# Re-timing the second and third ternary weight loads and their mean steps within the expert loop

A Trainium2 kernel in raw Bass, reviewed for correctness before it was run.

## The reference

~~~python
import numpy as np
import jax
import jax.numpy as jnp
def _softmax(x, axis=-1):
    return jax.nn.softmax(x, axis=axis)
def _gelu(x):
    return jax.nn.gelu(x, approximate=True)
def _silu(x):
    return jax.nn.silu(x)
def _sigmoid(x):
    return jax.nn.sigmoid(x)
def _layernorm(x, axis=-1, eps=1e-05):
    m = jnp.mean(x, axis=axis, keepdims=True)
    v = jnp.var(x, axis=axis, keepdims=True)
    return (x - m) / jnp.sqrt(v + eps)
def _scatter_add(tgt, idx, src, axis=0):
    return tgt.at[idx].add(src)
def _segment_sum(src, seg, n):
    return jax.ops.segment_sum(src, seg, n)
kernel_name = 'mk_xattn_ffn_d2_seqx_r8_4470fd'
def setup_inputs(seed: int=0):
    np.random.seed(seed)
    _w = jnp.asarray
    def _rec_inputs():
        import jax
        import jax.numpy as jnp
        _rk = jax.random.key(seed)
        x = 7.22e-05 + 1 * jax.random.normal(jax.random.fold_in(_rk, 1), (8, 100, 256), jnp.float32)
        _lenS = 100 - jax.random.randint(jax.random.fold_in(_rk, 7), (8,), 0, max(1, 100 // 4) + 1, jnp.int32)
        _lenS2 = 1444 - jax.random.randint(jax.random.fold_in(_rk, 8), (8,), 0, max(1, 1444 // 4) + 1, jnp.int32)
        _ctx_512P = jax.random.normal(jax.random.fold_in(_rk, 11), (8, 16, 64), jnp.float32)
        _ctx_512c = jax.random.dirichlet(jax.random.fold_in(_rk, 511), 0.3 * jnp.ones((16,), jnp.float32), (8, 1444))
        _ctx_512t = jnp.einsum('bsk,bkd->bsd', _ctx_512c, _ctx_512P)
        _ctx_512t = _ctx_512t * jax.lax.rsqrt(jnp.mean(jnp.square(_ctx_512t)) + 1e-12) * 0.953939
        ctx_512 = -0.000514642 + 1.00011 * (_ctx_512t + 0.3 * jax.random.normal(jax.random.fold_in(_rk, 611), (8, 1444, 64), jnp.float32))
        return (x, ctx_512)
    x, ctx_512 = _rec_inputs()
    def _L0_xattn_setup():
        import jax, jax.numpy as jnp
        import numpy as np
        B, S, H, NH, L = (2, 256, 256, 16, 64)
        HD = H // NH
        key = jax.random.key(seed)
        k1, k2, k3, k4, k5 = jax.random.split(key, 5)
        scale = 0.02
        return {'q': jax.random.normal(k1, (B, S, H), dtype=jnp.float32), 'latent_kv': jax.random.normal(k2, (B, S, L), dtype=jnp.float32), 'Wq': jax.random.normal(k3, (H, H), dtype=jnp.float32) * scale, 'Wkv_expand': jax.random.normal(k4, (2 * H, L), dtype=jnp.float32) * scale, 'Wout': jax.random.normal(k5, (H, H), dtype=jnp.float32) * scale}
    _L0_xattn_all = _L0_xattn_setup()
    _L0_xattn_in = {k: v for k, v in _L0_xattn_all.items() if k in ('Wq', 'Wkv_expand', 'Wout')}
    del _L0_xattn_all
    def _L0_ffn_setup():
        import jax, jax.numpy as jnp
        import numpy as np
        E, H, I = (8, 256, 512)
        TOP_K = 1
        B, S = (1, 256)
        key = jax.random.key(seed)
        ks = jax.random.split(key, 7)
        std = 0.02
        return {'hidden_states': jax.random.normal(ks[0], (B, S, H), dtype=jnp.float32), 'router_w': jax.random.normal(ks[1], (E, H), dtype=jnp.float32) * std, 'gate_up_proj': jax.random.normal(ks[2], (E, H, 2 * I), dtype=jnp.float32) * std, 'down_proj': jax.random.normal(ks[3], (E, I, H), dtype=jnp.float32) * std, 'shared_gate_w': jax.random.normal(ks[4], (H, I), dtype=jnp.float32) * std, 'shared_up_w': jax.random.normal(ks[5], (H, I), dtype=jnp.float32) * std, 'shared_down_w': jax.random.normal(ks[6], (I, H), dtype=jnp.float32) * std}
    _L0_ffn_all = _L0_ffn_setup()
    _L0_ffn_in = {k: v for k, v in _L0_ffn_all.items() if k in ('router_w', 'gate_up_proj', 'down_proj', 'shared_gate_w', 'shared_up_w', 'shared_down_w')}
    del _L0_ffn_all
    def _L1_xattn_setup():
        import jax, jax.numpy as jnp
        import numpy as np
        B, S, L = (2, 128, 128)
        DIM_Q, H, K, D_C, D_CQ, R = (256, 16, 128, 64, 192, 64)
        def _rope_tables(length, dim):
            inv = 1.0 / 10000.0 ** (jnp.arange(0, dim, 2, dtype=jnp.float32) / dim)
            f = jnp.arange(length, dtype=jnp.float32)[:, None] * inv[None, :]
            sin = jnp.repeat(jnp.sin(f), 2, axis=-1)
            cos = jnp.repeat(jnp.cos(f), 2, axis=-1)
            return (sin, cos)
        def _rotate_half(x):
            half = x.shape[-1] // 2
            return jnp.concatenate([-x[..., half:], x[..., :half]], axis=-1)
        def _apply_rope(x, sin, cos):
            return x * cos + _rotate_half(x) * sin
        key = jax.random.key(seed)
        ks = jax.random.split(key, 8)
        return {'hidden_q': jax.random.normal(ks[0], (B, S, DIM_Q), jnp.float32), 'kv_c': jax.random.normal(ks[1], (B, L, D_C), jnp.float32), 'Wq': jax.random.normal(ks[2], (H * K, DIM_Q), jnp.float32) / np.sqrt(DIM_Q).astype(np.float32), 'w_kc_q': jax.random.normal(ks[3], (H, K, D_CQ), jnp.float32) / np.sqrt(K).astype(np.float32), 'w_kc_kv': jax.random.normal(ks[4], (H, K, D_C), jnp.float32) / np.sqrt(K).astype(np.float32), 'W_qr': jax.random.normal(ks[5], (H, D_CQ, R), jnp.float32) / np.float32(np.sqrt(D_CQ) * np.sqrt(R)), 'W_kr': jax.random.normal(ks[6], (H, D_C, R), jnp.float32) / np.sqrt(D_C).astype(np.float32), 'Wo': jax.random.normal(ks[7], (DIM_Q, H * K), jnp.float32) / np.sqrt(H * K).astype(np.float32)}
    _L1_xattn_all = _L1_xattn_setup()
    _L1_xattn_in = {k: v for k, v in _L1_xattn_all.items() if k in ('Wq', 'w_kc_q', 'w_kc_kv', 'W_qr', 'W_kr', 'Wo')}
    del _L1_xattn_all
    def _L1_ffn_setup():
        import jax, jax.numpy as jnp
        import numpy as np
        EPS = 1e-05
        RMS_EPS = 1e-06
        def activation_quant(x, num_bits=8):
            qn = -2 ** (num_bits - 1)
            qp = 2 ** (num_bits - 1) - 1
            xf = x.astype(jnp.float32)
            s = qp / jnp.clip(jnp.max(jnp.abs(xf), axis=-1, keepdims=True), EPS, None)
            return (jnp.clip(jnp.round(xf * s), qn, qp) / s).astype(x.dtype)
        def weight_quant(w):
            wf = w.astype(jnp.float32)
            s = 1.0 / jnp.clip(jnp.mean(jnp.abs(wf)), EPS, None)
            return (jnp.clip(jnp.round(wf * s), -1.0, 1.0) / s).astype(w.dtype)
        def bit_linear(x, w):
            qx = x + jax.lax.stop_gradient(activation_quant(x) - x)
            qw = w + jax.lax.stop_gradient(weight_quant(w) - w)
            return jnp.einsum('bsh,oh->bso', qx, qw)
        def rms_norm(x, weight, eps=RMS_EPS):
            xf = x.astype(jnp.float32)
            var = jnp.mean(xf * xf, axis=-1, keepdims=True)
            return weight * (xf * jax.lax.rsqrt(var + eps)).astype(x.dtype)
        key = jax.random.key(seed)
        k1, k2, k3, k4 = jax.random.split(key, 4)
        B, S, H, I = (2, 256, 256, 1024)
        scale = 1.0 / np.sqrt(H)
        return {'x': jax.random.normal(k1, (B, S, H), dtype=jnp.float32), 'w_gate': jax.random.normal(k2, (I, H), dtype=jnp.float32) * scale, 'w_up': jax.random.normal(k3, (I, H), dtype=jnp.float32) * scale, 'w_down': jax.random.normal(k4, (H, I), dtype=jnp.float32) * (1.0 / np.sqrt(I)), 'ln_weight': jnp.ones((I,), dtype=jnp.float32)}
    _L1_ffn_all = _L1_ffn_setup()
    _L1_ffn_in = {k: v for k, v in _L1_ffn_all.items() if k in ('w_gate', 'w_up', 'w_down', 'ln_weight')}
    del _L1_ffn_all
    return {'x': x, 'ctx_512': ctx_512, 'L0_xattn_Wq': _L0_xattn_in['Wq'], 'L0_xattn_Wkv_expand': _L0_xattn_in['Wkv_expand'], 'L0_xattn_Wout': _L0_xattn_in['Wout'], 'L0_ffn_router_w': _L0_ffn_in['router_w'], 'L0_ffn_gate_up_proj': _L0_ffn_in['gate_up_proj'], 'L0_ffn_down_proj': _L0_ffn_in['down_proj'], 'L0_ffn_shared_gate_w': _L0_ffn_in['shared_gate_w'], 'L0_ffn_shared_up_w': _L0_ffn_in['shared_up_w'], 'L0_ffn_shared_down_w': _L0_ffn_in['shared_down_w'], 'L1_xattn_Wq': _L1_xattn_in['Wq'], 'L1_xattn_w_kc_q': _L1_xattn_in['w_kc_q'], 'L1_xattn_w_kc_kv': _L1_xattn_in['w_kc_kv'], 'L1_xattn_W_qr': _L1_xattn_in['W_qr'], 'L1_xattn_W_kr': _L1_xattn_in['W_kr'], 'L1_xattn_Wo': _L1_xattn_in['Wo'], 'L1_ffn_w_gate': _L1_ffn_in['w_gate'], 'L1_ffn_w_up': _L1_ffn_in['w_up'], 'L1_ffn_w_down': _L1_ffn_in['w_down'], 'L1_ffn_ln_weight': _L1_ffn_in['ln_weight']}
def reference(x, ctx_512, L0_xattn_Wq, L0_xattn_Wkv_expand, L0_xattn_Wout, L0_ffn_router_w, L0_ffn_gate_up_proj, L0_ffn_down_proj, L0_ffn_shared_gate_w, L0_ffn_shared_up_w, L0_ffn_shared_down_w, L1_xattn_Wq, L1_xattn_w_kc_q, L1_xattn_w_kc_kv, L1_xattn_W_qr, L1_xattn_W_kr, L1_xattn_Wo, L1_ffn_w_gate, L1_ffn_w_up, L1_ffn_w_down, L1_ffn_ln_weight):
    import jax
    import jax.numpy as jnp
    def _L0_xattn_ref(q, latent_kv, Wq, Wkv_expand, Wout):
        import jax, jax.numpy as jnp
        import numpy as np
        B, S, H, NH, L = (2, 256, 256, 16, 64)
        HD = H // NH
        b, sq, _ = q.shape
        sk = latent_kv.shape[1]
        qp = q @ Wq.T
        kv = latent_kv @ Wkv_expand.T
        k, v = jnp.split(kv, 2, axis=-1)
        qh = qp.reshape(b, sq, NH, HD).transpose(0, 2, 1, 3)
        kh = k.reshape(b, sk, NH, HD).transpose(0, 2, 1, 3)
        vh = v.reshape(b, sk, NH, HD).transpose(0, 2, 1, 3)
        inv_sqrt_d = 1.0 / jnp.sqrt(jnp.float32(HD))
        scores = jnp.einsum('bhqd,bhkd->bhqk', qh, kh) * inv_sqrt_d
        causal = jnp.tril(jnp.ones((sq, sk), dtype=bool))
        scores = jnp.where(causal, scores, jnp.finfo(scores.dtype).min)
        attn = jax.nn.softmax(scores, axis=-1)
        out = jnp.einsum('bhqk,bhkd->bhqd', attn, vh)
        out = out.transpose(0, 2, 1, 3).reshape(b, sq, H)
        return out @ Wout.T
    def _L0_ffn_ref(hidden_states, router_w, gate_up_proj, down_proj, shared_gate_w, shared_up_w, shared_down_w):
        import jax, jax.numpy as jnp
        import numpy as np
        E, H, I = (8, 256, 512)
        TOP_K = 1
        B, S = (1, 256)
        orig_shape = hidden_states.shape
        x = hidden_states.reshape(-1, H)
        T = x.shape[0]
        logits = x @ router_w.T
        top_vals, top_idx = jax.lax.top_k(logits, TOP_K)
        scores = jnp.full_like(logits, -jnp.inf)
        scores = scores.at[jnp.arange(T)[:, None], top_idx].set(top_vals)
        scores = jax.nn.sigmoid(scores.astype(jnp.float32)).astype(logits.dtype)
        xr = x[None, :, :] * scores.T[:, :, None]
        gate_up = jnp.einsum('eth,ehf->etf', xr, gate_up_proj)
        gate, up = jnp.split(gate_up, 2, axis=-1)
        routed = jnp.einsum('etf,efh->eth', up * jax.nn.silu(gate), down_proj)
        routed_sum = routed.sum(axis=0)
        shared = jax.nn.silu(x @ shared_gate_w) * (x @ shared_up_w) @ shared_down_w
        return (shared + routed_sum).reshape(orig_shape)
    def _L1_xattn_ref(hidden_q, kv_c, Wq, w_kc_q, w_kc_kv, W_qr, W_kr, Wo):
        import jax, jax.numpy as jnp
        import numpy as np
        B, S, L = (2, 128, 128)
        DIM_Q, H, K, D_C, D_CQ, R = (256, 16, 128, 64, 192, 64)
        def _rope_tables(length, dim):
            inv = 1.0 / 10000.0 ** (jnp.arange(0, dim, 2, dtype=jnp.float32) / dim)
            f = jnp.arange(length, dtype=jnp.float32)[:, None] * inv[None, :]
            sin = jnp.repeat(jnp.sin(f), 2, axis=-1)
            cos = jnp.repeat(jnp.cos(f), 2, axis=-1)
            return (sin, cos)
        def _rotate_half(x):
            half = x.shape[-1] // 2
            return jnp.concatenate([-x[..., half:], x[..., :half]], axis=-1)
        def _apply_rope(x, sin, cos):
            return x * cos + _rotate_half(x) * sin
        Bv, Sv, _ = hidden_q.shape
        _, Lv, _ = kv_c.shape
        q_hk = (hidden_q @ Wq.T).reshape(Bv, Sv, H, K)
        q_big = jnp.einsum('bshk,hkq->bshq', q_hk, w_kc_q)
        sin_q, cos_q = _rope_tables(Sv, D_CQ)
        q_big = _apply_rope(q_big, sin_q[None, :, None, :], cos_q[None, :, None, :])
        sin_k, cos_k = _rope_tables(Lv, D_C)
        kv_r = _apply_rope(kv_c, sin_k[None], cos_k[None])
        q_r = jnp.einsum('bshq,hqr->bhsr', q_big, W_qr)
        k_r = jnp.einsum('bld,hdr->bhlr', kv_r, W_kr)
        scores = jnp.einsum('bhsr,bhlr->bhsl', q_r, k_r)
        attn = jax.nn.softmax(scores, axis=-1)
        ctx_c = jnp.einsum('bhsl,bld->bhsd', attn, kv_r)
        ctx_lat = jnp.einsum('bhsd,hkd->bhsk', ctx_c, w_kc_kv)
        ctx = ctx_lat.transpose(0, 2, 1, 3).reshape(Bv, Sv, H * K)
        return ctx @ Wo.T
    def _L1_ffn_ref(x, w_gate, w_up, w_down, ln_weight):
        import jax, jax.numpy as jnp
        import numpy as np
        EPS = 1e-05
        RMS_EPS = 1e-06
        def activation_quant(x, num_bits=8):
            qn = -2 ** (num_bits - 1)
            qp = 2 ** (num_bits - 1) - 1
            xf = x.astype(jnp.float32)
            s = qp / jnp.clip(jnp.max(jnp.abs(xf), axis=-1, keepdims=True), EPS, None)
            return (jnp.clip(jnp.round(xf * s), qn, qp) / s).astype(x.dtype)
        def weight_quant(w):
            wf = w.astype(jnp.float32)
            s = 1.0 / jnp.clip(jnp.mean(jnp.abs(wf)), EPS, None)
            return (jnp.clip(jnp.round(wf * s), -1.0, 1.0) / s).astype(w.dtype)
        def bit_linear(x, w):
            qx = x + jax.lax.stop_gradient(activation_quant(x) - x)
            qw = w + jax.lax.stop_gradient(weight_quant(w) - w)
            return jnp.einsum('bsh,oh->bso', qx, qw)
        def rms_norm(x, weight, eps=RMS_EPS):
            xf = x.astype(jnp.float32)
            var = jnp.mean(xf * xf, axis=-1, keepdims=True)
            return weight * (xf * jax.lax.rsqrt(var + eps)).astype(x.dtype)
        h = jax.nn.silu(bit_linear(x, w_gate)) * bit_linear(x, w_up)
        h = rms_norm(h, ln_weight)
        return bit_linear(h, w_down)
    x = x + _L0_xattn_ref(_layernorm(x, axis=-1), ctx_512, L0_xattn_Wq, L0_xattn_Wkv_expand, L0_xattn_Wout)
    x = x + _L0_ffn_ref(_layernorm(x, axis=-1), L0_ffn_router_w, L0_ffn_gate_up_proj, L0_ffn_down_proj, L0_ffn_shared_gate_w, L0_ffn_shared_up_w, L0_ffn_shared_down_w)
    x = x + _L1_xattn_ref(_layernorm(x, axis=-1), ctx_512, L1_xattn_Wq, L1_xattn_w_kc_q, L1_xattn_w_kc_kv, L1_xattn_W_qr, L1_xattn_W_kr, L1_xattn_Wo)
    x = x + _L1_ffn_ref(_layernorm(x, axis=-1), L1_ffn_w_gate, L1_ffn_w_up, L1_ffn_w_down, L1_ffn_ln_weight)
    return x
_drawn_inputs = setup_inputs
def setup_inputs(seed=0):
    import zlib
    import numpy as np
    out = dict(_drawn_inputs(seed))
    spreads = {'L1_ffn_ln_weight': (1.0, 0.2)}
    factors = {'L0_xattn_Wq': 7.172,
     'L0_ffn_router_w': 3.408,
     'L0_ffn_gate_up_proj': 3.253,
     'L0_ffn_down_proj': 3.253}
    for name, (base, spread) in spreads.items():
        noise = np.random.default_rng([zlib.crc32(name.encode()), seed]).standard_normal(out[name].shape)
        drawn = base * np.exp(spread * noise) if base else spread * noise
        out[name] = jnp.asarray(drawn.astype(out[name].dtype))
    for name, factor in factors.items():
        out[name] = (out[name] * factor).astype(out[name].dtype)
    return out
~~~

## The kernel before

This version passed the check below.

Parts that the change does not touch are left out, as marked.

~~~python
from contextlib import ExitStack
import concourse.bass as bass
from concourse import mybir
F32 = mybir.dt.float32
F32R = mybir.dt.float32r
BF16 = mybir.dt.bfloat16
ALU = mybir.AluOpType
ACT = mybir.ActivationFunctionType
AX = mybir.AxisListType
B, S, D = 8, 100, 256
T = B * S
HT = T // 2
DC = D // 128
LC, CD = 1444, 64
NH, HD = 16, 16
HS = 32
HG = 4
NG = NH // HG
NE, FI = 8, 512
FM = FI // 128
QK, QB, RD = 128, 192, 64
KT = 12
KP = -(-LC // KT)
KL = LC - (KP - 1) * KT
GH = NH // 2
GQ = GH * S
MT = -(-NH * S // 128)
MN = 482
MSTART = (0, 481, 962)
F1 = 1024
FC = F1 // 128
SLOTS = NG * KT
LAG = 3
KEEP_AT, TURN_AT, SPREAD_AT = 3, 4, 5
X_SLOT = 0
KEY_SLOT = (7, 9, 11)
BIG_SLOT = (1, 4, 7, 10)
LAT_SLOT = (4, 7, 10, 12)
M_SLOT = (14, 18, 22, 24, 26, 28, 30, 32, 34, 36, 37, 39, 40)
MX_SLOT = 42
OUT_SLOT = 8
XQ_SLOT, GU_SLOT = 17, (19, 21)
SQ_SLOT, QH_SLOT = 22, (25, 27, 29, 31)
HQ_SLOT, DOWN_SLOT = 35, 38
X4_SLOT, H_NORM_SLOT = 12, 24
ROTATE_SLOT = (4, 5, 7, 8, 10, 11)
LN_EPS, RMS_EPS, Q_EPS, Q_MAX = 1e-5, 1e-6, 1e-5, 127.0
ROUND = 12582912.0
MASKED = -1e30
LO_ROW = 32
ITEMS = (NE + 1) * FM * 2
EBUF = 2
CHUNKS = (NE + 1) * FM
MEAN_ITEM = (14, 32, 51)
DOWN_LAG = 2
PT_BUF, PS_BUF = 3, 4
KV_BUF = 3
def key_rows(t):
    return KP if t < KL else KP - 1
def key_start(t):
    return t * KP if t <= KL else KL * KP + (t - KL) * (KP - 1)
def m_rows(i):
    return min(128, NH * S - 128 * i)
EARLY = 4
def max_bank(b, i):
    return 4 if b or (i > EARLY and i % 2) else 0
def groups_for(i):
    return (min(128 * (i + 1), NH * S) - 1) // HT + 1
def build(nc, x, ctx_in, wq0, wkv0, wout0, router, gate_up, down, sh_gate, sh_up, sh_down,
          wq1, kcq, kckv, wqr, wkr, wo1, fg, fu, fd, lnw, rope_q, rope_kc, rope_ks, out):
    with ExitStack() as ctx:
        def sem(name):
            return ctx.enter_context(nc.semaphore(name))
        total = 212544
        slab_at = -(-nc.sbuf_base // 64) * 64
        ctx.enter_context(nc.sbuf_tensor("slab", [128, total // 4 + 16], F32))
        cursor = [0]
        def size_of(shape, dt):
            n = 2 if dt == BF16 else 4
            for d in shape[1:]:
                n *= d
            return -(-n // 32) * 32
        def place(name, shape, dt=F32):
            at = cursor[0]
            cursor[0] += size_of(shape, dt)
            assert cursor[0] <= total, (name, cursor[0])
            return nc.alloc_sbuf_tensor_at(name, shape, dt, offset=slab_at + at)
        x_sb = place("x_sb", [S, B, D])
        ident = place("ident", [128, 128])
        ident_bf = place("ident_bf", [128, 128], BF16)
        sel = place("sel", [128, NE], F32R)
        mhalf = place("mhalf", [128, B])
        wqb = place("wqb", [128, DC, NH, 128])
        wqt = place("wqt", [128, DC, NH, QB - 128])
        amat = place("amat", [128, NH, 3, CD])
        bmat = place("bmat", [128, GH, D])
        ropeq = place("ropeq", [128, 4, S])
        wgT = place("wgT", [128, DC, F1], BF16)
        wuT = place("wuT", [128, DC, F1], BF16)
        wdT = place("wdT", [128, FC, D], BF16)
        wmean = place("wmean", [128, 3])
        wcol = place("wcol", [128, 3])
        wsum = place("wsum", [128, 3])
        winv = place("winv", [128, 3])
        stats = place("stats", [S, B, 6])
        mv = place("mv", [S, B, 2])
        veps = place("veps", [S, B])
        rstd = place("rstd", [S, B])
        top = place("top", [S, B])
        gatev = place("gatev", [S, B])
        pick = place("pick", [S, B])
        eq = place("eq", [S, B, NE])
        cand = place("cand", [S, B, NE])
        score = place("score", [S, B, NE])
        order = place("order", [S, NE])
        mx0 = [place(f"mx0_{i}", [S, NH]) for i in range(2)]
        rec0 = place("rec0", [S, NH])
        ones = place("ones", [128, CD])
        stats4 = place("stats4", [S, 6])
        mv4 = place("mv4", [S, 2])
        veps4 = place("veps4", [S, 1])
        rstd4 = place("rstd4", [S, 1])
        qsc = place("qsc", [S, 8])
        ssq = place("ssq", [S, 2])
        vh = place("vh", [S, 1])
        rstdh = place("rstdh", [S, 1])
        after_fixed = cursor[0]
        wkr_n = place("wkr_n", [CD, NH, RD])
        wqr_n = place("wqr_n", [QB // 2, 2 * NH, RD])
        lxyz = [place(f"lxyz{i}", [RD, 2, 3, 128]) for i in range(2)]
        wkrT = place("wkrT", [RD, NH, CD])
        kckv_n = place("kckv_n", [QK, NH, CD])
        wo_n = place("wo_n", [128, DC, NH * QK])
        woT = [place(f"woT{i}", [QK, 2, D]) for i in range(2)]
        end_1 = cursor[0]
        cursor[0] = after_fixed
        wq1_n = place("wq1_n", [QK, NH, D])
        kcq_n = place("kcq_n", [QK, NH, QB])
        after_qb = cursor[0]
        fw = place("fw", [128, 2 * F1])
        fq = [place(f"fq{i}", [128, 2 * F1], BF16) for i in range(3)]
        end_2 = cursor[0]
        cursor[0] = after_fixed
        kv = [place(f"kv{i}", [KP, KT, 2 * CD + 1], F32R) for i in range(2)]
        craw = [place(f"craw{i}", [KP, KT, CD]) for i in range(2)]
        ropekc = place("ropekc", [KP, KT, CD])
        ropeks = place("ropeks", [KP, KT, CD])
        kcos = place("kcos", [KP, 2, CD])
        ksin = place("ksin", [KP, 2, CD])
        kraw = place("kraw", [KP, 2, CD])
        y = [place(f"y{i}", [S, D]) for i in range(2)]
        assert cursor[0] <= after_qb
        cursor[0] = after_qb
        kv += [place(f"kv{i}", [KP, KT, 2 * CD + 1], F32R) for i in range(2, KV_BUF)]
        ctu = place("ctu", [128, GQ])
        ct = place("ct", [128, GQ])
        lnw_b = place("lnw_b", [S, F1])
        sums = [place(f"sums{i}", [CD + 1, HT]) for i in range(2)]
        end_3 = cursor[0]
        after_stage = max(end_1, end_2, end_3)
        cursor[0] = after_stage
        xnT = place("xnT", [128, DC, T])
        xn = place("xn", [S, B, D])
        wqT = place("wqT", [128, DC, NG, 128])
        wkT = place("wkT", [CD, NG, 128])
        wvT = place("wvT", [CD, D])
        woutT = place("woutT", [128, DC, D])
        routerT = place("routerT", [128, DC, NE])
        ctx0T = place("ctx0T", [CD, T])
        qT = place("qT", [128, NG, T])
        kT = place("kT", [128, NG, T])
        vaug = place("vaug", [S, B, NH, HD + 1])
        sm = [place(f"sm{i}", [S, NH, S]) for i in range(2)]
        turned_once = cursor[0]
        wq_n = place("wq_n", [128, DC, D])
        wout_n = place("wout_n", [128, DC, D])
        router_n = place("router_n", [NE, D])
        cursor[0] = turned_once
        pT = place("pT", [S, NH, S])
        mask = place("mask", [S, S])
        turned_once = cursor[0]
        wkv_n = place("wkv_n", [128, 4, CD])
        ctx0 = place("ctx0", [S, B, CD])
        cursor[0] = turned_once
        oT = place("oT", [128, DC, S])
        ao = place("ao", [S, D])
        cursor[0] = after_stage + size_of([128, DC, T], F32)
        xh = place("xh", [128, DC, T], F32R)
        xl = place("xl", [128, DC, T], F32R)
        scB = place("scB", [128, NE, T])
        egu = [place(f"egu{i}", [128, DC, 2, FM, 128]) for i in range(EBUF)]
        edn = [place(f"edn{i}", [128, FM, D]) for i in range(EBUF)]
        wgh = [place(f"wgh{i}", [128, DC, 2, 128], F32R) for i in range(2)]
        wgl = [place(f"wgl{i}", [128, DC, 2, 128], F32R) for i in range(2)]
        wdh = [place(f"wdh{i}", [128, D], F32R) for i in range(2)]
        wdl = [place(f"wdl{i}", [128, D], F32R) for i in range(2)]
        hf = place("hf", [128, HT])
        scT_at = cursor[0]
        hh = [place(f"hh{i}", [128, HT], F32R) for i in range(3)]
        hl = [place(f"hl{i}", [128, HT], F32R) for i in range(3)]
        cursor[0] = scT_at
        scT = place("scT", [128, T], F32R)
        cursor[0] = after_stage
        gs = [place(f"gs{i}", [128, HT]) for i in range(2)]
        sg = [place(f"sg{i}", [128, HT]) for i in range(2)]
        cursor[0] = after_stage + 3 * size_of([128, DC, T], F32)
        yT = place("yT", [128, DC, T])
        cursor[0] = after_stage
        khl = [place(f"khl{i}", [128, LC], F32R) for i in range(2)]
        kh1 = [place(f"kh1{i}", [CD + 1, LC], F32R) for i in range(2)]
        qh = [place(f"qh{i}", [128, NH * S], F32R) for i in range(2)]
        ql = [place(f"ql{i}", [CD + 1, NH * S], F32R) for i in range(2)]
        xyz = [place(f"xyz{i}", [128, 3, HG, S]) for i in range(2)]
        pt = [place(f"pt{i}", [KP, HT]) for i in range(PT_BUF)]
        ph = [place(f"ph{i}", [KP, HT], F32R) for i in range(PS_BUF)]
        pl = [place(f"pl{i}", [KP, HT], F32R) for i in range(PS_BUF)]
        xn3 = place("xn3", [S, D])
        x3T = place("x3T", [128, DC, S])
        nmx = [place(f"nmx{i}", [128, MT]) for i in range(2)]
        nmr = [place(f"nmr{i}", [MT, 128], F32R) for i in range(2)]
        xn4 = place("xn4", [S, D])
        xq = place("xq", [S, D], BF16)
        xqT = place("xqT", [128, DC, S], BF16)
        sg1 = place("sg1", [S, F1])
        h1 = place("h1", [S, F1])
        hq = place("hq", [S, F1], BF16)
        hqT = place("hqT", [128, FC, S], BF16)
        inv = [place(f"inv{i}", [S, HG]) for i in range(2)]
        ps = ctx.enter_context(nc.psum_tensor("ps", [128, 8, 512], F32))
        ld_x, ld_ctx0, ld_w0, ld_router = sem("ld_x"), sem("ld_ctx0"), sem("ld_w0"), sem("ld_router")
        ld_st1, ld_st2, ld_wo, ld_const = sem("ld_st1"), sem("ld_st2"), sem("ld_wo"), sem("ld_const")
        ld_f = [sem(f"ld_f{i}") for i in range(3)]
        ld_e = [sem(f"ld_e{i}") for i in range(EBUF)]
        ld_craw = [sem(f"ld_craw{i}") for i in range(2)]
        tails_set = sem("tails_set")
        ld_rk, ld_lnw = sem("ld_rk"), sem("ld_lnw")
        set_up, pool_step = sem("set_up"), sem("pool_step")
        dve_step = sem("dve_step")
        var_ready, rstd_ready, xn_ready = sem("var_ready"), sem("rstd_ready"), sem("xn_ready")
        w_turned, w_kept = sem("w_turned"), sem("w_kept")
        proj_done, proj_kept_a, proj_kept_v = sem("proj_done"), sem("proj_kept_a"), sem("proj_kept_v")
        st_turned, st_kept, st_product, st_product_kept = (
            sem("st_turned"), sem("st_kept"), sem("st_product"), sem("st_product_kept"))
        qb_product, qb_kept_a, qb_kept_v = sem("qb_product"), sem("qb_kept_a"), sem("qb_kept_v")
        w_abs, w_mean, w_scaled, w_quant = sem("w_abs"), sem("w_mean"), sem("w_scaled"), sem("w_quant")
        fq_turned, fq_kept = sem("fq_turned"), sem("fq_kept")
        s0_done, s0_masked, s0_max, s0_shifted, s0_exp = (
            sem("s0_done"), sem("s0_masked"), sem("s0_max"), sem("s0_shifted"), sem("s0_exp"))
        p0_turned, p0_kept_a, p0_kept_v = sem("p0_turned"), sem("p0_kept_a"), sem("p0_kept_v")
        pv0_done, ao_ready, o0_turned, o0_kept, out0_done, x1_ready = (
            sem("pv0_done"), sem("ao_ready"), sem("o0_turned"), sem("o0_kept"), sem("out0_done"), sem("x1_ready"))
        var2_ready, rstd2_ready, xn2_ready, xn2_turned, xn2_kept = (
            sem("var2_ready"), sem("rstd2_ready"), sem("xn2_ready"), sem("xn2_turned"), sem("xn2_kept"))
        logits_done, top_ready, gate_ready, score_ready = (
            sem("logits_done"), sem("top_ready"), sem("gate_ready"), sem("score_ready"))
        sc_clear, sel_ready = sem("sc_clear"), sem("sel_ready")
        sc_turned, sc_kept, sc_spread, sc_spread_kept_a, sc_spread_kept_v = (
            sem("sc_turned"), sem("sc_kept"), sem("sc_spread"), sem("sc_spread_kept_a"), sem("sc_spread_kept_v"))
        xh_ready, xl_ready, wg_hi, wg_lo, wd_hi, wd_lo = (
            sem("xh_ready"), sem("xl_ready"), sem("wg_hi"), sem("wg_lo"), sem("wd_hi"), sem("wd_lo"))
        gu_done, gs_ready, silu_done, hf_ready, hh_ready, hl_ready, down_done = (
            sem("gu_done"), sem("gs_ready"), sem("silu_done"), sem("hf_ready"), sem("hh_ready"), sem("hl_ready"), sem("down_done"))
        y_kept_a, y_kept_v, y_turned, x2_ready = sem("y_kept_a"), sem("y_kept_v"), sem("y_turned"), sem("x2_ready")
        var3_ready, rstd3_ready, xn3_ready, x3_turned, x3_kept = (
            sem("var3_ready"), sem("rstd3_ready"), sem("xn3_ready"), sem("x3_turned"), sem("x3_kept"))
        kv_ready, k_turned, k_kept = (
            sem("kv_ready"), sem("k_turned"), sem("k_kept"))
        qbig_done, rope_done, q_done, q_hi, q_lo = (
            sem("qbig_done"), sem("rope_done"), sem("q_done"), sem("q_hi"), sem("q_lo"))
        m_done, m_reduced, m_turned, m_kept = sem("m_done"), sem("m_reduced"), sem("m_turned"), sem("m_kept")
        max_row = [sem(f"max_row{i}") for i in range(2)]
        s_done, ph_ready, pl_ready, pv_done = (
            sem("s_done"), sem("ph_ready"), sem("pl_ready"), sem("pv_done"))
        sums_kept, sums_turned, sums_inverted, c_kept, sum_spread, c_ready, o_done, x3_ready = (
            sem("sums_kept"), sem("sums_turned"), sem("sums_inverted"), sem("c_kept"), sem("sum_spread"), sem("c_ready"), sem("o_done"), sem("x3_ready"))
        var4_ready, rstd4_ready, xq_ready, xq_turned, xq_kept = (
            sem("var4_ready"), sem("rstd4_ready"), sem("xq_ready"), sem("xq_turned"), sem("xq_kept"))
        g_done, u_done, silu1_done, h1_part, h1_ready, h1_square = (
            sem("g_done"), sem("u_done"), sem("silu1_done"), sem("h1_part"), sem("h1_ready"), sem("h1_square"))
        varh_ready, rstdh_ready, hq_ready, hq_turned, hq_kept = (
            sem("varh_ready"), sem("rstdh_ready"), sem("hq_ready"), sem("hq_turned"), sem("hq_kept"))
        down1_done, y_ready = sem("down1_done"), sem("y_ready")
        y_stored = [sem(f"y_stored{i}") for i in range(2)]
        SET_UP = 7 + NE
        LG_AT = 400
        ST1 = 16
        block = ctx.enter_context(nc.Block())
        def load_expert(sp, e):
            g, d, s = egu[e % EBUF][:, :, :, :, :].rearrange("p c a m q -> p c a (m q)"), edn[e % EBUF], ld_e[e % EBUF]
            if e == 0:
                sp.dma_start(g[:, :, 0, :], sh_gate.rearrange("(c p) n -> p c n", p=128)).then_inc(s, 16)
                sp.dma_start(g[:, :, 1, :], sh_up.rearrange("(c p) n -> p c n", p=128)).then_inc(s, 16)
                sp.dma_start(d[:, :, :], sh_down.rearrange("(m p) n -> p m n", p=128)).then_inc(s, 16)
            else:
                sp.dma_start(egu[e % EBUF][:, :, :, :, :].rearrange("p c a m q -> p c (a m q)"),
                             gate_up[e - 1].rearrange("(c p) n -> p c n", p=128)).then_inc(s, 16)
                sp.dma_start(d[:, :, :], down[e - 1].rearrange("(m p) n -> p m n", p=128)).then_inc(s, 16)
        def load_ternary(sp, i):
            if i:
                sp.wait_ge(w_scaled, i)
            dst = fw[:, :].rearrange("p (r n) -> p r n", r=2 if i == 2 else FC)
            sp.dma_start(dst, (fg, fu, fd)[i].rearrange("(r p) n -> p r n", p=128)).then_inc(ld_f[i], 16)
        def expert_loaded(e):
            return 32 * (e // EBUF + 1) + (16 if e % EBUF == 0 else 0)
        def split_slot(k):
            i = k // 2 + (k % 2 == 0)
            return i if 2 <= i < CHUNKS else None
        def load_keys(sp, b):
            if b >= 2:
                sp.wait_ge(kv_ready, KT // 2 * (b - 1))
            c = craw[b % 2]
            sp.dma_start(c[0:KP - 1, :, :], ctx_in[b, 0:(KP - 1) * KT, :].rearrange("(p t) d -> p t d", t=KT)).then_inc(ld_craw[b % 2], 16)
            sp.dma_start(c[KP - 1:KP, 0:KL, :], ctx_in[b, (KP - 1) * KT:LC, :].rearrange("(p t) d -> p t d", t=KL)).then_inc(ld_craw[b % 2], 16)
        def store_y(sp, b):
            sp.wait_ge(y_ready, b + 1)
            sp.dma_start(out[b], y[b % 2][:, :]).then_inc(y_stored[b % 2], 16)
        @block.sync
        def _(sp):
            sp.dma_start(x_sb[:, :, :], x.rearrange("b s d -> s b d")).then_inc(ld_x, 16)
            sp.dma_start(wq_n[:, :, :], wq0.rearrange("(r p) d -> p r d", p=128)).then_inc(ld_w0, 16)
            sp.dma_start(wkv_n[:, :, :], wkv0.rearrange("(r p) d -> p r d", p=128)).then_inc(ld_w0, 16)
            sp.dma_start(wout_n[:, :, :], wout0.rearrange("(r p) d -> p r d", p=128)).then_inc(ld_w0, 16)
            sp.dma_start(ctx0[:, :, :], ctx_in[:, 0:S, :].rearrange("b s d -> s b d")).then_inc(ld_ctx0, 16)
            sp.dma_start(router_n[:, :], router).then_inc(ld_router, 16)
            sp.dma_start(wkr_n[:, :, :], wkr.rearrange("h d r -> d h r")).then_inc(ld_st1, 16)
            sp.dma_start(wqr_n[:, :, :], wqr.rearrange("h (a q) r -> q (h a) r", a=2)).then_inc(ld_st1, 16)
            sp.dma_start(kckv_n[:, :, :], kckv.rearrange("h k d -> k h d")).then_inc(ld_wo, 16)
            sp.dma_start(wo_n[:, :, :], wo1.rearrange("(r p) k -> p r k", p=128)).then_inc(ld_wo, 16)
            sp.dma_start(ropeq[:, :, :], rope_q).then_inc(ld_const, 16)
            sp.wait_ge(st_product, ST1)
            sp.wait_ge(st_kept, ST1)
            sp.dma_start(wq1_n[:, :, :], wq1.rearrange("(h k) d -> k h d", k=QK)).then_inc(ld_st2, 16)
            sp.dma_start(kcq_n[:, :, :], kcq.rearrange("h k q -> k h q")).then_inc(ld_st2, 16)
            load_ternary(sp, 0)
            sp.wait_ge(out0_done, B)
            sp.wait_ge(o0_kept, B)
            sp.wait_ge(x1_ready, B)
            sp.wait_ge(xn2_turned, B)
            for e in range(EBUF):
                load_expert(sp, e)
            sp.wait_ge(qb_product, NH)
            for dst, src in ((ropekc, rope_kc), (ropeks, rope_ks)):
                sp.dma_start(dst[0:KP - 1, :, :], src[0:(KP - 1) * KT, :].rearrange("(p t) d -> p t d", t=KT)).then_inc(ld_rk, 16)
                sp.dma_start(dst[KP - 1:KP, 0:KL, :], src[(KP - 1) * KT:LC, :].rearrange("(p t) d -> p t d", t=KL)).then_inc(ld_rk, 16)
            load_keys(sp, 0)
            load_keys(sp, 1)
            load_ternary(sp, 1)
            for e in range(EBUF, NE + 1):
                sp.wait_ge(wg_lo, FM * (e - EBUF + 1))
                sp.wait_ge(wd_lo, FM * (e - EBUF + 1))
                load_expert(sp, e)
                if e == 5:
                    load_ternary(sp, 2)
            sp.wait_ge(fq_turned, 6)
            sp.dma_start(lnw_b[:, :], lnw.rearrange("(a n) -> a n", a=1).to_broadcast([S, F1])).then_inc(ld_lnw, 16)
            for b in range(B):
                sp.wait_ge(m_kept, b + 1)
                if b >= 2:
                    sp.wait_ge(s_done, SLOTS * (b - 1))
                row = ql[b % 2][CD:CD + 1, :].bitcast(F32)
                for i0, n in ((0, MT - 1), (MT - 1, 1)):
                    w = m_rows(i0)
                    sp.dma_start(row[:, 128 * i0:128 * i0 + n * w].rearrange("a (i q) -> a i q", q=w),
                                 nmr[b % 2][i0:i0 + n, 0:w].bitcast(F32)).then_inc(max_row[b % 2], 16)
                if b + 2 < B:
                    load_keys(sp, b + 2)
                if b >= 2:
                    store_y(sp, b - 2)
            store_y(sp, B - 2)
            store_y(sp, B - 1)
            for i in range(2):
                sp.wait_ge(y_stored[i], 16 * B // 2)
        def rotate_keys(pool, step, b, j):
            c, k = craw[b % 2], kv[b % KV_BUF]
            h = CD // 2
            r, t = slice(0, key_rows(2 * j)), slice(2 * j, 2 * j + 2)
            if j == 0:
                pool.wait_ge(ld_craw[b % 2], 32 * (b // 2 + 1))
                if b >= KV_BUF:
                    pool.wait_ge(pv_done, SLOTS * (b - KV_BUF + 1))
            nc.gpsimd.tensor_tensor(kcos[r, :, :], c[r, t, :], ropekc[r, t, :], ALU.mult)
            nc.gpsimd.tensor_tensor(ksin[r, :, 0:h], c[r, t, h:CD], ropeks[r, t, 0:h], ALU.mult)
            step(nc.gpsimd.tensor_tensor(ksin[r, :, h:CD], c[r, t, 0:h], ropeks[r, t, h:CD], ALU.mult))
            step(nc.gpsimd.tensor_tensor(kraw[r, :, :], kcos[r, :, :], ksin[r, :, :], ALU.add))
            step(nc.gpsimd.tensor_copy(k[r, t, CD:2 * CD], kraw[r, :, :]))
            nc.gpsimd.tensor_tensor(k[r, t, 0:CD], kraw[r, :, :], k[r, t, CD:2 * CD].bitcast(F32), ALU.subtract)\
                .then_inc(kv_ready, 1)
            pool.wait_ge(kv_ready, KT // 2 * b + j + 1)
        def norm_x4(pool, power, b):
            pool.wait_ge(var4_ready, b + 1)
            power(rstd4[:, :], veps4[:, :], S).then_inc(rstd4_ready, 1)
        def norm_h(pool, power, b):
            pool.wait_ge(varh_ready, b + 1)
            power(rstdh[:, :], vh[:, :], S).then_inc(rstdh_ready, 1)
        @block.gpsimd
        def _(pool):
            steps = [0]
            def step(ins):
                steps[0] += 1
                ins.then_inc(pool_step, 1)
                pool.wait_ge(pool_step, steps[0])
            def power(dst, src, rows):
                return nc.gpsimd.tensor_tensor(dst, src, mhalf[0:rows, 0:src.shape[1]], ALU.pow)
            step(nc.gpsimd.memset(ident[:, :], 0.0))
            step(nc.gpsimd.affine_select(out=ident[:, :], in_=ident[:, :], compare_op=ALU.not_equal, fill=1.0,
                                         base=0, pattern=[[-1, 128]], channel_multiplier=1))
            nc.gpsimd.tensor_copy(ident_bf[:, :], ident[:, :]).then_inc(set_up, 1)
            nc.gpsimd.memset(mhalf[:, :], -0.5).then_inc(set_up, 1)
            nc.gpsimd.memset(ones[:, :], 1.0).then_inc(set_up, 1)
            nc.gpsimd.memset(wqT[:, :, :, :], 0.0).then_inc(set_up, 1)
            nc.gpsimd.memset(wkT[:, :, :], 0.0).then_inc(set_up, 1)
            nc.gpsimd.memset(vaug[:, :, :, HD:HD + 1], 1.0).then_inc(set_up, 1)
            for e in range(NE):
                nc.gpsimd.memset(order[:, e:e + 1], float(NE - e)).then_inc(set_up, 1)
            step(nc.gpsimd.memset(mask[:, :], 0.0))
            nc.gpsimd.affine_select(out=mask[:, :], in_=mask[:, :], compare_op=ALU.is_ge, fill=MASKED,
                                    base=0, pattern=[[-1, S]], channel_multiplier=1).then_inc(set_up, 1)
            pool.wait_ge(set_up, SET_UP)
            pool.wait_ge(var_ready, 1)
            power(rstd[:, :], veps[:, :], S).then_inc(rstd_ready, 1)
            for i in range(B + 2):
                if i < B:
                    pool.wait_ge(s0_max, i + 1)
                    nc.gpsimd.tensor_tensor(sm[i % 2][:, :, :], sm[i % 2][:, :, :],
                                            mx0[i % 2][:, :].unsqueeze(2).to_broadcast([S, NH, S]),
                                            ALU.subtract).then_inc(s0_shifted, 1)
                if i >= 2:
                    b = i - 2
                    pool.wait_ge(var2_ready, b + 1)
                    power(rstd[:, b:b + 1], veps[:, b:b + 1], S).then_inc(rstd2_ready, 1)
            pool.wait_ge(xn2_kept, B)
            pool.wait_ge(out0_done, B)
            nc.gpsimd.memset(scT[:, :].bitcast(F32), 0.0).then_inc(sc_clear, 1)
            pool.wait_ge(sc_clear, 1)
            pool.wait_ge(qb_product, NH)
            for i in range(2):
                step(nc.gpsimd.memset(kv[i][:, :, 2 * CD:2 * CD + 1].bitcast(F32), 1.0))
            pool.wait_ge(ld_rk, 64)
            for b in range(2):
                for j in range(KT // 2):
                    rotate_keys(pool, step, b, j)
            for i in range(3):
                pool.wait_ge(w_abs, i + 1)
                nc.gpsimd.partition_all_reduce(wsum[:, i:i + 1], wcol[:, i:i + 1], 128,
                                               bass.bass_isa.ReduceOp.add).then_inc(w_mean, 1)
                pool.wait_ge(w_quant, 2 * i + 1)
                step(nc.gpsimd.tensor_scalar(fw[:, :], fw[:, :], winv[:, i:i + 1], 1.0, ALU.mult, ALU.min))
                step(nc.gpsimd.tensor_scalar(fw[:, :], fw[:, :], -1.0, ROUND, ALU.max, ALU.add))
                nc.gpsimd.tensor_scalar(fq[i][:, :], fw[:, :], ROUND, None, ALU.subtract).then_inc(w_scaled, 1)
                pool.wait_ge(w_scaled, i + 1)
                pool.wait_ge(w_quant, 2 * i + 2)
            pool.wait_ge(var3_ready, 1)
            power(rstd[:, :], veps[:, :], S).then_inc(rstd3_ready, 1)
            pool.wait_ge(fq_turned, 6)
            for i in range(2, KV_BUF):
                step(nc.gpsimd.memset(kv[i][:, :, 2 * CD:2 * CD + 1].bitcast(F32), 1.0))
            for i in range(2):
                step(nc.gpsimd.memset(nmx[i][:, :], 0.0))
                nc.gpsimd.memset(kh1[i][CD:CD + 1, :].bitcast(F32), 1.0).then_inc(tails_set, 1)
                pool.wait_ge(tails_set, i + 1)
            for b in range(B):
                for s in range(SLOTS):
                    k = SLOTS * b + s
                    pool.wait_ge(ph_ready, k + 1)
                    if k >= PS_BUF:
                        pool.wait_ge(pv_done, k - PS_BUF + 1)
                    r = slice(0, key_rows(k % KT))
                    nc.gpsimd.tensor_tensor(pl[k % PS_BUF][r, :], pt[k % PT_BUF][r, :], ph[k % PS_BUF][r, :].bitcast(F32),
                                            ALU.subtract).then_inc(pl_ready, 1)
                    if b and s == X4_SLOT:
                        pool.wait_ge(pl_ready, k + 1)
                        norm_x4(pool, power, b - 1)
                    if b and s == H_NORM_SLOT:
                        pool.wait_ge(pl_ready, k + 1)
                        norm_h(pool, power, b - 1)
                    if b + 2 < B and s in ROTATE_SLOT:
                        rotate_keys(pool, step, b + 2, ROTATE_SLOT.index(s))
            pool.wait_ge(pl_ready, SLOTS * B)
            norm_x4(pool, power, B - 1)
            norm_h(pool, power, B - 1)
        @block.tensor
        def _(pe):
            mm, turn = nc.tensor.matmul, nc.tensor.transpose
            def job_bank(n):
                if n >= 4:
                    pe.wait_ge(w_kept, n - 3)
                return ps[:, 4 + n % 4, :]
            pe.wait_ge(set_up, SET_UP)
            pe.wait_ge(ld_w0, 48)
            for n, src in ((0, wq_n), (2, wout_n)):
                if n == 2:
                    o = job_bank(1)
                    for r in range(4):
                        last = turn(o[0:CD, 128 * r:128 * r + 128], wkv_n[:, r, :], ident[:, :])
                    last.then_inc(w_turned, 1)
                o = job_bank(n)
                for c in range(DC):
                    for r in range(DC):
                        last = turn(o[:, (DC * c + r) * 128:(DC * c + r + 1) * 128],
                                    src[:, r, 128 * c:128 * c + 128], ident[:, :])
                last.then_inc(w_turned, 1)
            pe.wait_ge(ld_ctx0, 16)
            for n in (3, 4):
# ... lines 504 to 903 left out
            for b in range(B):
# ... lines 905 to 907 left out
                for s in range(SLOTS):
# ... lines 909 to 916 left out
                    if b + 1 < B:
                        if s == X_SLOT:
                            turn_x3(b + 1)
                        if s in BIG_SLOT:
                            q_big(b + 1, BIG_SLOT.index(s))
                        if s in LAT_SLOT:
                            q_latent(b + 1, LAT_SLOT.index(s))
                    if b + 1 < B and s in KEY_SLOT:
                        turn_keys(b + 1, KEY_SLOT.index(s))
                    if b:
                        if s == OUT_SLOT:
# ... lines 928 to 930 left out
                        if s in GU_SLOT:
                            gate_and_up(b - 1, GU_SLOT.index(s))
                        if s == HQ_SLOT:
                            turn_hq(b - 1)
                        if s == DOWN_SLOT:
                            ffn_down(b - 1)
                    if b + 1 < B:
                        if s in M_SLOT:
                            if b:
                                feed_forward_read(b - 1, s)
                            max_tile(b + 1, M_SLOT.index(s))
                        if s == MX_SLOT:
                            turn_max(b + 1)
# ... lines 944 to 955 left out
        def _(act):
# ... lines 957 to 1135 left out
            for b in range(B):
                for s in range(SLOTS):
# ... lines 1138 to 1146 left out
                    if b + 1 < B:
                        if s == X_SLOT:
                            keep_x3(b + 1)
                        if s in KEY_SLOT:
                            keep_keys(b + 1, KEY_SLOT.index(s))
                        if s in LAT_SLOT:
                            keep_q(b + 1, LAT_SLOT.index(s))
                    if (b or s >= KT) and s % KT == KEEP_AT:
                        keep_context(NG * b + s // KT - 1)
# ... lines 1156 to 1172 left out
        def _(dve):
# ... lines 1174 to 1293 left out
            for k in range(ITEMS):
                e, n = k // (2 * FM), k % 2
                if k in MEAN_ITEM:
                    weight_mean(MEAN_ITEM.index(k))
                if e == 0:
                    up = ps[:, 6 + n, 0:HT]
# ... lines 1300 to 1441 left out
            for b in range(B):
                for s in range(SLOTS):
# ... lines 1444 to 1447 left out
                    if b + 1 < B:
                        if s in BIG_SLOT:
                            rope(b + 1, BIG_SLOT.index(s))
                        if s in LAT_SLOT:
                            low_q(b + 1, LAT_SLOT.index(s))
                    if b:
                        if s == OUT_SLOT:
# ... lines 1455 to 1457 left out
                        if s in GU_SLOT:
                            hidden(b - 1, GU_SLOT.index(s))
                        if s == SQ_SLOT:
                            hidden_norm(b - 1)
                        if s in QH_SLOT:
                            quantise_h(b - 1, QH_SLOT.index(s))
                        if s == DOWN_SLOT:
                            result(b - 1)
                    if b + 1 < B and s in M_SLOT:
                        reduce_max(b + 1, M_SLOT.index(s))
                    if s == MX_SLOT and b + 2 < B:
                        norm_x3(b + 2)
# ... lines 1470 to 1479 left out
def rope_tables():
# ... lines 1481 to 1491 left out
    rope_q[:, 2] = np.tile(cos_q[:, 128:QB].T, (2, 1))
    rope_q[:, 3] = np.tile(turned[:, 128:QB].T, (2, 1))
# ... lines 1494 to 1496 left out
_INS = ['x', 'ctx_512', 'L0_xattn_Wq', 'L0_xattn_Wkv_expand', 'L0_xattn_Wout', 'L0_ffn_router_w',
# ... lines 1498 to 1500 left out
def kernel(**inputs):
# ... lines 1502 to 1508 left out
    for name in _INS + list(tables):
        a = _np.ascontiguousarray(tables[name] if name in tables else inputs[name])
        arrays[f"in_{name}_dram"] = a
        args.append(nc.dram_tensor(f"in_{name}_dram", a.shape, _mybir.dt.from_np(a.dtype), kind="ExternalInput").ap())
    args.append(nc.dram_tensor("out_0_dram", (B, S, D), F32, kind="ExternalOutput").ap())
# ... lines 1514 to 1517 left out
~~~

## The change

The layer-1 feed-forward weights pass one at a time through the single staging tile `fw`, where they are averaged, scaled and rounded while the layer-0 experts run. The change stops the second load from holding up the expert prefetches: the sync queue now issues it after expert 5's load, and the third after expert 8's. The positions are named by `TERNARY_AFTER`, and `MEAN_ITEM` moves the vector engine's mean steps from items 32 and 51 to 36 and 54 to match. The arithmetic is unchanged.

~~~diff
--- before.py
+++ after.py
@@ -50,9 +50,10 @@
 LO_ROW = 32
 ITEMS = (NE + 1) * FM * 2
 EBUF = 2
 CHUNKS = (NE + 1) * FM
-MEAN_ITEM = (14, 32, 51)
+TERNARY_AFTER = (5, 8)
+MEAN_ITEM = (14, 36, 54)
 DOWN_LAG = 2
 PT_BUF, PS_BUF = 3, 4
 KV_BUF = 3
 def key_rows(t):
@@ -343,15 +344,14 @@
                 sp.dma_start(dst[0:KP - 1, :, :], src[0:(KP - 1) * KT, :].rearrange("(p t) d -> p t d", t=KT)).then_inc(ld_rk, 16)
                 sp.dma_start(dst[KP - 1:KP, 0:KL, :], src[(KP - 1) * KT:LC, :].rearrange("(p t) d -> p t d", t=KL)).then_inc(ld_rk, 16)
             load_keys(sp, 0)
             load_keys(sp, 1)
-            load_ternary(sp, 1)
             for e in range(EBUF, NE + 1):
                 sp.wait_ge(wg_lo, FM * (e - EBUF + 1))
                 sp.wait_ge(wd_lo, FM * (e - EBUF + 1))
                 load_expert(sp, e)
-                if e == 5:
-                    load_ternary(sp, 2)
+                if e in TERNARY_AFTER:
+                    load_ternary(sp, 1 + TERNARY_AFTER.index(e))
             sp.wait_ge(fq_turned, 6)
             sp.dma_start(lnw_b[:, :], lnw.rearrange("(a n) -> a n", a=1).to_broadcast([S, F1])).then_inc(ld_lnw, 16)
             for b in range(B):
                 sp.wait_ge(m_kept, b + 1)
~~~

## The check

The check is the build for the chip, then a run in the instruction-level simulator with its race detector on. The run must end, and the outputs must be finite and agree with the reference within bounds. The ways it can end:

A. it passes
B. a data race: two accesses to the same memory (SBUF, PSUM or DRAM) that nothing orders, a PSUM bank conflict among them
C. a semaphore race: a wait that different increments can meet, or an increment or clear that is not ordered with a wait and can change what the wait sees
D. deadlock or hang: instructions wait on each other for ever, whether the build finds the cycle, the simulator stops, or the run times out
E. NaN or inf turns up in an output or on the way
F. wrong values: finite, but they differ from the reference by more than the check allows
G. a read of memory that was never written or still holds another tile's data, or an access out of bounds
H. the build refuses the kernel: no space, an operand or instruction that the hardware rules do not allow, or a check of the builder such as low-precision accumulation
I. the chip stops the program with an error

## The review, before the run

**What moved.** SP previously ran `load_ternary(sp, 1)` before the expert loop and `load_ternary(sp, 2)` after e = 5. They now follow e = 5 and e = 8. DVE calls `weight_mean` at the top of items 14, 36 and 54. Every queue is in order, so each new load position must come before its DVE consumer.

**Tile `fw`, safe.** SP writes it, Pool reads it and rewrites it in place, and the mean step reads it.
- Load i still waits `sp.wait_ge(w_scaled, i)`. Pool raises that on its last read of `fw`, the subtract into `fq[i]`.
- Each load has its own `ld_f[i]`, so no count is shared.
- The region that `fw` occupies is unchanged.

**Expert buffers, safe.** Each `load_expert` still follows `wg_lo` and `wd_lo` at `FM * (e - EBUF + 1)`. The `expert_loaded` totals do not change, because ternary loads use other semaphores.

**First mean, item 14, safe.** `load_ternary(sp, 0)` is issued long before. Experts 2 to 5 no longer wait for `w_scaled` to reach 1, which only loosens the order.

**Second mean, item 36.**
- The load follows expert 5, which needs `wg_lo` and `wd_lo` at 4·(5−1) = 16, meaning chunks 0 to 15.
- `split_slot(k)` gives chunk k/2+1 at even k and k//2 at odd k. A chunk's gate/up weights are needed at item 2c, so the even slot must be gate/up and the odd slot must be down.
- Chunk 15 is therefore split at items 28 (gate/up) and 31 (down), both before 36.
- `w_scaled` ≥ 1 comes from item 14 and Pool. This position closes.

**Third mean, item 54: the place of least trust.**
- The load follows expert 8, which needs `wg_lo` and `wd_lo` at 4·(8−1) = 28, meaning chunks 0 to 27.
- Chunk 27's gate/up split falls at item 52. Its down split falls at k = 2·27+1 = 55.
- The low parts are a difference of two tensors. Pool's program is fully shown and never raises `wd_lo`. ScalarE's scale-and-bias form cannot take a second full tensor. That leaves DVE.
- On reaching item 54, DVE has raised `wd_lo` only to 27; its last down split was chunk 26 at item 53.
- `if k in MEAN_ITEM: weight_mean(...)` is the first thing in the item. The body is hidden, but either half of it needs the third matrix. The absolute sum needs `ld_f[2]`. The reciprocal needs `w_mean`, which Pool gives only after `pool.wait_ge(w_abs, i + 1)`.

The cycle would be:
- DVE at item 54 waits for the third `fw` load.
- SP waits at `sp.wait_ge(wd_lo, FM * (e - EBUF + 1))` with value 28, in front of both `load_expert(sp, 8)` and `load_ternary(sp, 2)`.
- The 28th `wd_lo` comes from DVE item 55, behind the blocked wait.

Pool stands at `w_abs` ≥ 3, and PE and ACT run dry soon after. In the old code the third load needed `wd_lo` only at 16, reached at item 31, well before item 51.

**Could the split run earlier than its slot?** There are two `wdl` tiles, so chunk 27 reuses chunk 25's tile. Chunk 25 covers items 50 and 51, and `DOWN_LAG = 2` puts their down products at about 52 and 53. Splitting chunk 27 before the top of item 54 would need a look-ahead that nothing shown suggests. The hidden DVE body is the only remaining doubt.

**Other classes.**
- No PSUM bank, shape, dtype or access pattern changes.
- No new semaphore is shared, and all increments keep their totals.
- Numerics are identical if the run ends.
- No new unwritten reads: the consumers of `fq` still wait on the same chain.

A mean position after item 55 would remove the cycle, and so would issuing the load after e = 7. That one needs 24 chunks, reached at item 47.

Chances: A 11%, B 2%, C 1%, D 83%, E 0.5%, F 1%, G 0.5%, H 0.5%, I 0.5%.

Forecast: D

## The result

The version deadlocked.

~~~text
DeadlockException: Deadlock detected!
simulate(): machine quiescent with 14 timeline(s) still parked — deadlock:
  core 0 I-10928: parked on SemWait { wait: SyncWait { sync_type: semaphore, id: 179, ant_name: Some("gs_ready"), wait_mode: sem_ge_imm, wait_value: Some(47), wait_reg: None }, receive_overhead_ns: 8 }
  core 0 I-10930: parked on DeviceAcquire { device: Engine { engine: Activation, component: WAIT_STAGE }, role: OTHER, parts: DeviceParts { mask: 65535, mode: 0 } }
  core 0 I-14326: parked on SemWait { wait: SyncWait { sync_type: semaphore, id: 110, ant_name: Some("ld_f2"), wait_mode: sem_ge_imm, wait_value: Some(16), wait_reg: None }, receive_overhead_ns: 7 }
  core 0 I-14328: parked on DeviceAcquire { device: Engine { engine: DVE, component: WAIT_STAGE }, role: OTHER, parts: DeviceParts { mask: 65535, mode: 0 } }
  core 0 I-14329: parked on DeviceAcquire { device: Engine { engine: DVE, component: WAIT_STAGE }, role: OTHER, parts: DeviceParts { mask: 65535, mode: 0 } }
  core 0 I-15771: parked on DeviceAcquire { device: Engine { engine: Pool, component: WAIT_STAGE }, role: OTHER, parts: DeviceParts { mask: 65535, mode: 0 } }
  core 0 I-272: parked on SemWait { wait: SyncWait { sync_type: semaphore, id: 177, ant_name: Some("wd_lo"), wait_mode: sem_ge_imm, wait_value: Some(28), wait_reg: None }, receive_overhead_ns: 0 }
  core 0 I-4304: parked on SemWait { wait: SyncWait { sync_type: semaphore, id: 175, ant_name: Some("wg_lo"), wait_mode: sem_ge_imm, wait_value: Some(29), wait_reg: None }, receive_overhead_ns: 12 }
  core 0 I-559: parked on SemWait { wait: SyncWait { sync_type: semaphore, id: 136, ant_name: Some("w_abs"), wait_mode: sem_ge_imm, wait_value: Some(3), wait_reg: None }, receive_overhead_ns: 35 }
  core 0 I-561: parked on DeviceAcquire { device: Engine { engine: Pool, component: WAIT_STAGE }, role: OTHER, parts: DeviceParts { mask: 65535, mode: 0 } }
  core 0 I-563: parked on DeviceAcquire { device: Engine { engine: Pool, component: WAIT_STAGE }, role: OTHER, parts: DeviceParts { mask: 65535, mode: 0 } }
  core 0 I-565: parked on DeviceAcquire { device: Engine { engine: Pool, component: WAIT_STAGE }, role: OTHER, parts: DeviceParts { mask: 65535, mode: 0 } }
  core 0 I-568: parked on DeviceAcquire { device: Engine { engine: Pool, component: WAIT_STAGE }, role: OTHER, parts: DeviceParts { mask: 65535, mode: 0 } }
  Core 0: SP waits for DVE, DVE waits for SP.
[cut]
~~~

## The repair

A later version passed the same check. Against the failing version:

~~~diff
--- before.py
+++ after.py
@@ -45,20 +45,20 @@
 X4_SLOT, H_NORM_SLOT = 12, 24
 ROTATE_SLOT = (4, 5, 7, 8, 10, 11)
 LN_EPS, RMS_EPS, Q_EPS, Q_MAX = 1e-5, 1e-6, 1e-5, 127.0
 ROUND = 12582912.0
 MASKED = -1e30
 LO_ROW = 32
 ITEMS = (NE + 1) * FM * 2
 EBUF = 2
 CHUNKS = (NE + 1) * FM
-TERNARY_AFTER = (5, 8)
-MEAN_ITEM = (14, 36, 54)
+TERNARY_AFTER = (5, 7)
+MEAN_ITEM = (14, 36, 53)
 DOWN_LAG = 2
 PT_BUF, PS_BUF = 3, 4
 KV_BUF = 3
 def key_rows(t):
     return KP if t < KL else KP - 1
 def key_start(t):
     return t * KP if t <= KL else KL * KP + (t - KL) * (KP - 1)
 def m_rows(i):
     return min(128, NH * S - 128 * i)
~~~

## Why

**The two queues in code order.** With `TERNARY_AFTER = (5, 8)`, SP's last expert trip, e = 8, runs in this order:
1. `sp.wait_ge(wg_lo, FM * (e - EBUF + 1))`, value 4·(8 − 2 + 1) = 28.
2. `sp.wait_ge(wd_lo, FM * (e - EBUF + 1))`, value 28.
3. `load_expert(sp, 8)`.
4. `load_ternary(sp, 2)`, whose transfer raises `ld_f[2]`.

DVE's item loop, with `MEAN_ITEM = (14, 36, 54)`, runs in this order:
1. At item 54, `weight_mean(MEAN_ITEM.index(k))` handles the third matrix, ahead of the rest of the item.
2. At item 55, `split_slot(55)` gives 55 // 2 + 0 = 27, the down split of chunk 27. This is the 28th `wd_lo`.

**Who waits for whom.** DVE's wait for `ld_f2` comes before the 28th `wd_lo` in its own queue. SP's wait for the 28th `wd_lo` comes before the third ternary load in its own queue. Each holds what the other needs, behind its own wait.

**The message agrees.** One line is parked on `ld_f2` with value 16, the single transfer's increment. Another is parked on `wd_lo` with value 28, which among SP's waits only e = 8 produces. The closing line reads `SP waits for DVE, DVE waits for SP.`

SP stands at `wd_lo`, so it has passed its `wg_lo` wait of 28. The line parked on `wg_lo` with value 29 shows that the 29th had not come. `wg_lo` therefore stood at exactly 28, which is chunk 27's gate/up split at item 52 and not yet chunk 28's at item 54.

The other waiters are consequences. Pool waits for `w_abs` at 3, the third matrix's absolute sum, which cannot come before the third load. ScalarE waits for `gs_ready` at 47. That fits item 54 if the eight shared-expert items do not raise it, but the raising code is among the omitted lines.

**What the change lost.** Before it, the third load followed e = 5 and needed counts of 16, complete at item 31. The mean came at item 51. The change moved the load's requirement to item 55 and the mean only to item 54.

**The repair.** `TERNARY_AFTER = (5, 7)` removes the cycle. Trip e = 7 needs counts of 4·(7 − 1) = 24, so chunks 0 to 23. Chunk 23 is split at items 44 (gate/up) and 47 (down), both before the mean. This is a real cure, because SP's wait is now met by work that precedes DVE's wait.

`MEAN_ITEM` going from 54 to 53 does not break the cycle. With the load still after e = 8, item 53 is also earlier than item 55. With the load after e = 7, item 54 would also be later than item 47. Neither half was run alone.

The second load and item 36 have nothing to do with the fault: that load needs 16, complete at item 31, and the repair keeps both positions.

**Not settled.** The body of `weight_mean` and the split calls are omitted above, so the engine that raises `wd_lo` and the item that does so come from `split_slot` and the message. The evidence does not show why 53 was chosen.

## On a chip

Yes, the chip would hang too: the SP and DVE queues run in order, and the two semaphore waits can only be met by instructions behind the other wait. This rests on the printed code and the tool's message, and on the Trainium skill's page "Debugging Trainium Hangs", which names unsatisfiable semaphore waits as a cause of kernel hangs and describes the execution timeout that follows. No chip run is shown.

## The review in hindsight

The review named the cycle and chose the right letter. The deciding step was to turn SP's count into an item number, "Its down split falls at k = 2·27+1 = 55", and to compare it with the mean at item 54.

That step rested on even slots being gate/up and odd slots being down, inferred from when a chunk's weights are first needed. The message bears it out: SP had passed its `wg_lo` wait of 28 and parked on `wd_lo` at 28.

The review also gave the load after e = 7, needing 24 chunks reached at item 47, which is the part of the repair that cures the fault. Its other proposal, a mean position after item 55, is not run.

## What to carry to other kernels

When a load is moved later in an in-order queue, compute the last count it must now wait behind and convert that count to the producer's loop trip. Where producer and consumer share an engine, the consumer's wait for the load must come after the instruction in that trip that raises the count. Check each moved pair separately: here the second pair (item 31 before 36) was sound, while the third was not (the count comes in item 55, the mean at the top of item 54).
